# A change to a kernel

A Trainium2 kernel in Tile. Each change is traced through the code before it is run; then its result is given, and at the end why.

## The inputs

The reference program's inputs, by name, type and shape:

~~~text
L0_attn_u: float32 [4, 1024, 128]
L0_attn_A_log: float32 [128, 16]
L0_attn_W_x: float32 [96, 128]
L0_attn_W_dt: float32 [128, 64]
L0_attn_b_dt: float32 [128]
L0_attn_D_param: float32 [128]
L0_ffn_w_router: float32 [8, 128]
L0_ffn_w_up: float32 [8, 512, 128]
L0_ffn_b_up: float32 [8, 512]
L0_ffn_w_down: float32 [8, 128, 512]
L0_ffn_b_down: float32 [8, 128]
L1_attn_w_lin: float32 [496, 128]
L1_ffn_Wqkv: float32 [6, 128, 3072]
L1_ffn_q_scale: float32 [6, 64]
L1_ffn_k_scale: float32 [6, 64]
L1_ffn_Wo: float32 [6, 1024, 128]
L1_ffn_ln_g: float32 [6, 128]
L1_ffn_ln_b: float32 [6, 128]
L1_ffn_W1: float32 [6, 128, 682]
L1_ffn_b1: float32 [6, 682]
L1_ffn_W2: float32 [6, 341, 128]
L1_ffn_b2: float32 [6, 128]
~~~

## The kernel

This version passes the check below. Parts that the changes do not touch are left out, as marked.

~~~python
from contextlib import ExitStack
import numpy as np
import concourse.bass as bass
import concourse.tile as tile
from concourse import mybir
# ... lines 6 to 11 stand in the diff
PSUM = bass.MemoryType.PSUM
P = 128
NB, SEQ, D = 4, 1024, 128
NT = NB * SEQ
NTILE = NT // P
TPB = SEQ // P
BLK = 512
NBLK = NT // BLK
STATE, RANK = 16, 64
NEXP, UP = 8, 512
NUC = UP // P
# ... lines 23 to 52 stand in the diff
        return ps1.tile([P, 512], F32, tag="ps1", name=name)
    def banks(name):
        return ps2.tile([P, 2, 512], F32, tag="ps2", name=name)
    def layernorm(dst, src, n):
        st = small.tile([P, n, 6], F32, tag="st", name="st")
        mv = small.tile([P, n, 2], F32, tag="mv", name="mv")
        rs = small.tile([P, n], F32, tag="rs", name="rs")
        for g in range(n):
# ... lines 61 to 67 stand in the diff
            )
    def transpose4(name, pieces):
        ps = bank(name)
        v = ps.rearrange("p (g f) -> p g f", g=4)
        for g, piece in enumerate(pieces):
            p, m = piece.shape
            nc.tensor.transpose(v[:m, g, :p], piece, ident[:p, :p])
        return v
    def outer_norm_T(pool, dst, name):
        for blk in range(NBLK):
            xn = pool.tile([P, 4, D], F32, tag="xn", name=f"{name}_xn")
            layernorm(xn, x[:, 4 * blk : 4 * blk + 4, :], 4)
            ps = transpose4(f"{name}_T", [xn[:, g, :] for g in range(4)])
            nc.scalar.copy(dst(blk), ps.rearrange("p g f -> p (g f)"))
    def add_normed(pool, blk, yT, name):
        ps = transpose4(f"{name}_b", [yT[:, g * P : (g + 1) * P] for g in range(4)])
        yn = pool.tile([P, 4, D], F32, tag="xn", name=f"{name}_yn")
# ... lines 85 to 100 stand in the diff
    with tc.tile_pool(name="m1", bufs=1) as one, tc.tile_pool(name="m2", bufs=2) as two, tc.tile_pool(
        name="m3", bufs=3
    ) as three:
        wx = one.tile([P, RANK + 2 * STATE], F32, name="wx")
        wdt = one.tile([RANK, D], F32, name="wdt")
        bdt = one.tile([P, 1], F32, name="bdt")
        dpar = one.tile([P, 1], F32, name="dpar")
        a_neg = one.tile([P, STATE], F32, name="a_neg")
        for t, k in ((wx, "W_xT"), (wdt, "W_dtT"), (bdt, "b_dt"), (dpar, "D_param"), (a_neg, "A_log")):
            dma(out=t, in_=io[k])
        nc.scalar.activation(a_neg, a_neg, AF.Exp)
        nc.vector.tensor_scalar(a_neg, a_neg, -1.0, None, ALU.mult)
        wrep = one.tile([P, 2 * STATE, P], F32, name="wrep")
        nc.vector.tensor_copy(wrep, wx[:, RANK:, None].to_broadcast([P, 2 * STATE, P]))
        uT = one.tile([P, NT], F32, name="uT")
        dt = one.tile([P, NT], F32, name="dt")
        ex = one.tile([P, NT], F32, name="ex")
        outer_norm_T(two, lambda blk: uT[:, blk * BLK : (blk + 1) * BLK], "m")
        for blk in range(NBLK):
            sl = slice(blk * BLK, (blk + 1) * BLK)
            pr = bank("pr")
            nc.tensor.matmul(pr[:RANK, :], wx[:, :RANK], uT[:, sl], start=True, stop=True)
            dtr = two.tile([RANK, BLK], F32, name="dtr")
            nc.scalar.copy(dtr, pr[:RANK, :])
            pz = bank("pz")
            nc.tensor.matmul(pz, wdt, dtr, start=True, stop=True)
            za = two.tile([P, BLK], F32, name="za")
            nc.scalar.activation(za, pz, AF.Abs, bias=bdt)
            nc.scalar.activation(ex[:, sl], za, AF.Exp, scale=-1.0)
            nc.vector.tensor_scalar(dt[:, sl], pz, bdt, 0.0, ALU.add, ALU.max)
        for b in range(NB):
            sl = slice(b * SEQ, (b + 1) * SEQ)
            w = two.tile([P, SEQ], F32, name="w")
            lw = two.tile([P, SEQ], F32, name="lw")
            nc.vector.tensor_scalar(w, ex[:, sl], 1.0, None, ALU.add)
            nc.scalar.activation(lw, w, AF.Ln)
            nc.vector.scalar_tensor_tensor(w, w, -1.0, ex[:, sl], ALU.add, ALU.subtract)
            nc.gpsimd.tensor_tensor(out=lw, in0=lw, in1=w, op=ALU.subtract)
            nc.gpsimd.tensor_tensor(out=dt[:, sl], in0=dt[:, sl], in1=lw, op=ALU.add)
        for b in range(NB):
            sl = slice(b * SEQ, (b + 1) * SEQ)
            dtu = two.tile([P, SEQ], F32, name="dtu")
            nc.gpsimd.tensor_tensor(out=dtu, in0=dt[:, sl], in1=uT[:, sl], op=ALU.mult)
            y = two.tile([P, SEQ], F32, name="y")
            def spread(n, name):
                ps = banks(name)
                for j in range(2):
                    nc.tensor.matmul(
                        ps[:, j, :],
                        wrep[:, n, :],
                        uT[:, b * SEQ + j * BLK : b * SEQ + (j + 1) * BLK],
# ... lines 152 to 154 left out
                return ps.rearrange("p j f -> p (j f)")
            for n in range(STATE):
                ab = three.tile([P, SEQ], F32, name="ab")
                nc.scalar.activation(ab, dt[:, sl], AF.Exp, scale=a_neg[:, n : n + 1])
                h = three.tile([P, SEQ], F32, name="h")
                db = three.tile([P, SEQ], F32, name="db")
                nc.vector.tensor_tensor(out=db, in0=spread(n, "bsel"), in1=dtu, op=ALU.mult)
                nc.vector.tensor_tensor_scan(h, ab, db, 0.0, ALU.mult, ALU.add)
                hc = y if n == 0 else db
                nc.vector.tensor_tensor(out=hc, in0=spread(STATE + n, "csel"), in1=h, op=ALU.mult)
                if n:
                    nc.gpsimd.tensor_tensor(out=y, in0=y, in1=hc, op=ALU.add)
            nc.vector.scalar_tensor_tensor(y, uT[:, sl], dpar, y, ALU.mult, ALU.add)
            for j in range(2):
                add_normed(two, 2 * b + j, y[:, j * BLK : (j + 1) * BLK], "m")
def moe(tc, io, banks, bank, outer_norm_T, add_normed, transpose4, ident):
    nc = tc.nc
    dma = nc.sync.dma_start
    with tc.tile_pool(name="e1", bufs=1) as one, tc.tile_pool(name="e2", bufs=2) as two, tc.tile_pool(
        name="e3", bufs=4
    ) as four:
        wr = one.tile([P, NEXP], F32, name="wr")
        bup = one.tile([P, NEXP, NUC], F32, name="bup")
        bdn = one.tile([NEXP, D], F32, name="bdn")
        wup = one.tile([P, NEXP, UP], F32, name="wup")
        wdn = one.tile([P, NEXP, NUC, D], F32, name="wdn")
        for t, k in ((wr, "w_rT"), (bup, "b_upT"), (bdn, "b_dn")):
            dma(out=t, in_=io[k])
        for e in range(NEXP):
            dma(out=wup[:, e, :], in_=io["w_upT"][:, e, :])
            dma(out=wdn[:, e, :, :], in_=io["w_dnT"][:, e, :, :])
        xT = one.tile([P, NT], F32, name="xT")
        outer_norm_T(two, lambda blk: xT[:, blk * BLK : (blk + 1) * BLK], "e")
        pl = bank("pl")[:, : NTILE * NEXP].rearrange("p (t e) -> p t e", e=NEXP)
        for t in range(NTILE):
            nc.tensor.matmul(pl[:, t, :], xT[:, t * P : (t + 1) * P], wr, start=True, stop=True)
        lg = one.tile([P, NTILE, NEXP], F32, name="lg")
        nc.vector.tensor_copy(lg, pl)
        rank = one.tile([P, NEXP], F32, name="rank")
        for e in range(NEXP):
            nc.gpsimd.memset(rank[:, e : e + 1], float(NEXP - e))
        full = [P, NTILE, NEXP]
        gates = one.tile(full, F32, name="gates")
        top = one.tile([P, 2, NTILE], F32, name="top")
        best = one.tile([P, NTILE], F32, name="best")
        hot = [one.tile(full, F32, name=f"hot{i}") for i in range(2)]
        for i in range(2):
            nc.vector.tensor_reduce(out=top[:, i, :], in_=lg, op=ALU.max, axis=AX.X)
            nc.vector.tensor_tensor(
                out=hot[i], in0=lg, in1=top[:, i, :, None].to_broadcast(full), op=ALU.is_equal
            )
            nc.vector.tensor_tensor(
                out=hot[i], in0=hot[i], in1=rank[:, None, :].to_broadcast(full), op=ALU.mult
            )
            nc.vector.tensor_reduce(out=best, in_=hot[i], op=ALU.max, axis=AX.X)
            nc.vector.tensor_tensor(
                out=hot[i],
                in0=rank[:, None, :].to_broadcast(full),
# ... lines 213 to 215 left out
            if i == 0:
                nc.vector.tensor_scalar(gates, hot[0], -2.0 * 1.5e38, 1.5e38, ALU.mult, ALU.add)
                nc.vector.tensor_scalar(gates, gates, 2.0, None, ALU.mult)
                nc.vector.tensor_tensor(out=lg, in0=lg, in1=gates, op=ALU.min)
        ed = one.tile([P, NTILE], F32, name="ed")
        wgt = one.tile([P, 2, NTILE], F32, name="wgt")
        nc.vector.tensor_tensor(out=ed, in0=top[:, 1, :], in1=top[:, 0, :], op=ALU.subtract)
        nc.scalar.activation(ed, ed, AF.Exp)
        nc.vector.tensor_scalar(best, ed, 1.0, None, ALU.add)
        nc.vector.reciprocal(wgt[:, 0, :], best)
        nc.vector.tensor_tensor(out=wgt[:, 1, :], in0=ed, in1=wgt[:, 0, :], op=ALU.mult)
        for i in range(2):
            nc.vector.tensor_tensor(
                out=hot[i], in0=hot[i], in1=wgt[:, i, :, None].to_broadcast(full), op=ALU.mult
            )
        nc.vector.tensor_tensor(out=gates, in0=hot[0], in1=hot[1], op=ALU.add)
        gT = one.tile([NEXP, NT], F32, name="gT")
        for q in range(NBLK):
            ps = transpose4("gTp", [gates[:, 4 * q + g, :] for g in range(4)])
            nc.scalar.copy(
                gT[:, q * BLK : (q + 1) * BLK], ps[:NEXP].rearrange("p g f -> p (g f)")
            )
        sel = one.tile([NEXP, NEXP, P], F32, name="sel")
        nc.vector.tensor_copy(sel, ident[:NEXP, :NEXP, None].to_broadcast([NEXP, NEXP, P]))
        for blk in range(NBLK):
            sl = slice(blk * BLK, (blk + 1) * BLK)
            py = banks("py")[:, 0, :]
            nc.tensor.matmul(py, bdn, gT[:, sl], start=True, stop=False)
            def down(e, uc, hg):
                last = e == NEXP - 1 and uc == NUC - 1
                nc.tensor.matmul(py, wdn[:, e, uc, :], hg, start=False, stop=last)
            waiting = []
            for e in range(NEXP):
                pg = bank("pg")
                nc.tensor.matmul(pg, sel[:, e, :], gT[:, sl], start=True, stop=True)
                gb = two.tile([P, BLK], F32, name="gb")
                nc.scalar.copy(gb, pg)
                for uc in range(NUC):
                    pu = bank("pu")
                    nc.tensor.matmul(
                        pu, wup[:, e, uc * P : (uc + 1) * P], xT[:, sl], start=True, stop=True
                    )
                    hg = four.tile([P, BLK], F32, name="hg")
                    nc.scalar.activation(hg, pu, AF.Gelu, bias=bup[:, e, uc : uc + 1])
                    nc.vector.tensor_tensor(out=hg, in0=hg, in1=gb, op=ALU.mult)
                    waiting.append((e, uc, hg))
                    if len(waiting) > 2:
                        down(*waiting.pop(0))
            for w in waiting:
                down(*w)
            yT = two.tile([P, BLK], F32, name="yT")
            nc.scalar.copy(yT, py)
            add_normed(two, blk, yT, "e")
def dynconv(tc, io, banks, bank, outer_norm_T, add_normed, ident):
    nc = tc.nc
    dma = nc.sync.dma_start
    with tc.tile_pool(name="c1", bufs=1) as one, tc.tile_pool(name="c2", bufs=2) as two:
        wl = one.tile([P, CH * CK], F32, name="wl")
        dma(out=wl, in_=io["w_linT"])
        row = PADL + SEQ
        xp = one.tile([P, NB, row], F32, name="xp")
        nc.gpsimd.memset(xp[:, :, :PADL], 0.0)
        outer_norm_T(
            two,
            lambda blk: xp[:, blk // 2, PADL + (blk % 2) * BLK : PADL + (blk % 2 + 1) * BLK],
            "c",
        )
        for blk in range(NBLK):
            b = blk // 2
            yT = two.tile([P, BLK], F32, name="yT")
            for g in range(4):
                t0 = (blk % 2) * BLK + g * P
                pw = bank("pw")
                nc.tensor.matmul(
                    pw[:, : CH * CK], xp[:, b, PADL + t0 : PADL + t0 + P], wl, start=True, stop=True
                )
                pv = pw[:, : CH * CK].rearrange("p (h k) -> p h k", k=CK)
                mx = two.tile([P, CH], F32, name="mx")
                nc.vector.tensor_reduce(out=mx, in_=pv, op=ALU.max, axis=AX.X)
                ew = two.tile([P, CH, CK], F32, name="ew")
                nc.vector.tensor_tensor(
                    out=ew, in0=pv, in1=mx[:, :, None].to_broadcast([P, CH, CK]), op=ALU.subtract
                )
                nc.scalar.activation(ew, ew, AF.Exp)
                sm = two.tile([P, CH], F32, name="sm")
                nc.vector.tensor_reduce(out=sm, in_=ew, op=ALU.add, axis=AX.X)
                nc.vector.reciprocal(sm, sm)
                nc.vector.tensor_tensor(
                    out=ew, in0=ew, in1=sm[:, :, None].to_broadcast([P, CH, CK]), op=ALU.mult
                )
                wr = two.tile([P, CK, CH, CR], F32, name="wr")
                for r in range(CR):
                    eng = nc.gpsimd if r % 4 == 0 else nc.scalar
                    copy = eng.tensor_copy if r % 4 == 0 else eng.copy
                    copy(wr[:, :, :, r], ew.rearrange("p h k -> p k h"))
                pr = two.tile([P, CK, P], F32, name="pr")
                for k0 in range(0, CK, 8):
                    n = min(8, CK - k0)
                    pb = banks("pb").rearrange("p j (k f) -> p (j k) f", f=P)
                    for k in range(n):
                        nc.tensor.transpose(
                            pb[:, k, :], wr[:, k0 + k].rearrange("p h r -> p (h r)"), ident
                        )
                    nc.vector.tensor_tensor(
                        out=pr[:, k0 : k0 + n, :],
                        in0=pb[:, :n, :],
                        in1=window(xp[:, b, :], t0 + k0, n, P),
                        op=ALU.mult,
                    )
                nc.vector.tensor_reduce(
                    out=yT[:, g * P : (g + 1) * P],
                    in_=pr.rearrange("p k f -> p f k"),
                    op=ALU.add,
# ... lines 329 to 584 stand in the diff
    inv_freq = (f(1.0) / f(10000.0) ** (half / f(DH))).astype(f)
    t = np.arange(SEQ, dtype=f)
    fr = t[:, None] * inv_freq[None, :]
    base = (half + f(0.4 * DH)) / f(1.4 * DH)
    sc = base[None, :] ** ((t - f(SEQ // 2)) / f(WIN // 2))[:, None]
    cos, sin = np.cos(fr), np.sin(fr)
    rows = []
    for s in (f(8.0) * sc, f(1.0) / sc):
        rows.append(np.concatenate([cos * s, cos * s], -1))
        rows.append(np.concatenate([-sin * s, sin * s], -1))
# ... lines 595 to 605 stand in the diff
    swap = lambda a: np.concatenate([a[:, DH // 2 :], a[:, : DH // 2]], -1)
    return {
        "u": c(i["L0_attn_u"]),
        "A_log": c(i["L0_attn_A_log"]),
        "W_xT": c(i["L0_attn_W_x"].T),
        "W_dtT": c(i["L0_attn_W_dt"].T),
        "b_dt": c(i["L0_attn_b_dt"][:, None]),
        "D_param": c(i["L0_attn_D_param"][:, None]),
        "w_rT": c(i["L0_ffn_w_router"].T),
        "w_upT": c(i["L0_ffn_w_up"].transpose(2, 0, 1)),
        "b_upT": c(i["L0_ffn_b_up"].reshape(NEXP, NUC, P).transpose(2, 0, 1)),
# ... lines 617 to 623 stand in the diff
        "ln_bT": c(i["L1_ffn_ln_b"].T),
        "W1": c(i["L1_ffn_W1"]),
        "b1T": c(i["L1_ffn_b1"].T),
        "W2": c(i["L1_ffn_W2"]),
        "b2T": c(i["L1_ffn_b2"].T),
        "rot": rotary(),
        "mask": band(),
    }
def kernel(**inputs):
    import concourse.bacc as bacc
    from concourse.bass_utils import run_bass_kernel_spmd
    nc = bacc.Bacc("TRN2", target_bir_lowering=False, num_devices=1)
    given = layouts({k: np.asarray(v) for k, v in inputs.items()})
    arrays = {f"in_{k}": a for k, a in given.items()}
    io = {
        k: nc.dram_tensor(f"in_{k}", a.shape, mybir.dt.from_np(a.dtype), kind="ExternalInput").ap()
        for k, a in given.items()
    }
    out = nc.dram_tensor("out_0", (NB, SEQ, D), F32, kind="ExternalOutput").ap()
    with tile.TileContext(nc) as tc:
        sandwich(tc, io, out)
    r = run_bass_kernel_spmd(nc, [arrays], core_ids=[0])
    return r.results[0]["out_0"]
~~~

## The check

Each version is built for the chip and then run in the instruction-level simulator with its race detector on. The run must end, and the outputs must be finite and agree with the reference within bounds. A version can fail by a data race, a semaphore race, a deadlock, NaN or inf, wrong values, a read of memory that it has not written, or a refusal by the build. The simulator fills memory that was never written with NaN and refuses most reads of bytes that still belong to an earlier tile. Tile gives a tile its slot at its first write; tiles of one tag take their slots in the order in which the code first writes them, while other ready work may be reordered; a deadlock over slots is found when the kernel is built. The race detector takes semaphore waits and drains, with what follows from them, as order. Queue order serves between TensorE's matmuls and transposes, except in the row-tile case below; on another engine it does not order a compute instruction's write after an earlier compute instruction's read, whatever the distance. It also counts as data races, when nothing orders them, two engines on one PSUM bank and 32-partition quadrant, reads included; two matmuls from different row tiles of one tiling mode into one bank and quadrant; and two Pool instructions in which different Q7 cores both read or both write the same 16 partitions, the cores being counted from each operand's start partition. A wait on an engine's compute instruction covers its earlier compute instructions. Most reads of SBUF or PSUM bytes last written under another tensor's name are refused, padding included.

## Change 1, to the kernel above

~~~diff
--- before.py
+++ after.py
@@ -6,6 +6,7 @@
 from concourse.masks import make_identity
 from concourse._compat import with_exitstack
 F32 = mybir.dt.float32
+BF16 = mybir.dt.bfloat16
 AF = mybir.ActivationFunctionType
 ALU = mybir.AluOpType
 AX = mybir.AxisListType
@@ -23,30 +24,33 @@
 CH, CK, CR = 16, 31, 8
 PADL = CK - 1
 DEPTH, HEADS, DH, WIN = 6, 16, 64, 32
+PRE = 3 * WIN
 INNER = HEADS * DH
 DI = 341
-KC = 96
 EPS = 1e-5
-BIG = 3.0e38
+BIG = 1.0e30
 DI_CHUNKS = [(0, 128), (128, 128), (256, 85)]
 def window(ap, first, n_outer, n_inner):
     base = ap[:, first : first + 1]
     return bass.AP(base.tensor, base.offset, [list(base.ap[0]), [1, n_outer], [1, n_inner]])
 @with_exitstack
-def sandwich(ctx: ExitStack, tc: tile.TileContext, io: dict, out: bass.AP, stages=(1, 2, 3, 4)):
+def sandwich(ctx: ExitStack, tc: tile.TileContext, io: dict, out: bass.AP):
     nc = tc.nc
     dma = nc.sync.dma_start
     const = ctx.enter_context(tc.tile_pool(name="const", bufs=1))
     small = ctx.enter_context(tc.tile_pool(name="small", bufs=4))
-    ps1 = ctx.enter_context(tc.tile_pool(name="ps1", bufs=4, space=PSUM))
-    ps2 = ctx.enter_context(tc.tile_pool(name="ps2", bufs=2, space=PSUM))
+    front = ctx.enter_context(ExitStack())
+    ps1 = front.enter_context(tc.tile_pool(name="ps1", bufs=4, space=PSUM))
+    ps2 = front.enter_context(tc.tile_pool(name="ps2", bufs=2, space=PSUM))
     ident = const.tile([P, P], F32, name="ident")
     make_identity(nc, ident)
-    mhalf = const.tile([P, HEADS], F32, name="mhalf")
+    mhalf = const.tile([P, 2, HEADS], F32, name="mhalf")
     nc.gpsimd.memset(mhalf, -0.5)
-    x = const.tile([P, NTILE, D], F32, name="x")
+    x = front.enter_context(tc.tile_pool(name="xp", bufs=1)).tile([P, NTILE, D], F32, name="x")
     xin = io["u"].rearrange("b (t p) d -> p (b t) d", p=P)
     xout = out.rearrange("b (t p) d -> p (b t) d", p=P)
+    dram = ctx.enter_context(tc.tile_pool(name="dram", bufs=1, space=bass.MemoryType.DRAM))
+    kept = [dram.tile([P, 4, D], F32, name=f"kept{blk}") for blk in range(NBLK)]
     for b in range(NB):
         dma(out=x[:, b * TPB : (b + 1) * TPB, :], in_=xin[:, b * TPB : (b + 1) * TPB, :])
     def bank(name):
@@ -61,7 +65,7 @@
             nc.vector.bn_stats(out=st[:, g, :], in_=src[:, g, :])
             nc.vector.bn_aggr(out=mv[:, g, :], in_=st[:, g, :])
         nc.vector.tensor_scalar(rs, mv[:, :, 1], EPS, None, ALU.add)
-        nc.gpsimd.tensor_tensor(out=rs, in0=rs, in1=mhalf[:, :n], op=ALU.pow)
+        nc.gpsimd.tensor_tensor(out=rs, in0=rs, in1=mhalf[:, 0, :n], op=ALU.pow)
         for g in range(n):
             nc.vector.tensor_scalar(
                 dst[:, g, :], src[:, g, :], mv[:, g, 0:1], rs[:, g : g + 1], ALU.subtract, ALU.mult
@@ -85,16 +89,13 @@
         layernorm(yn, ps, 4)
         xs = x[:, 4 * blk : 4 * blk + 4, :]
         nc.gpsimd.tensor_tensor(out=xs, in0=xs, in1=yn, op=ALU.add)
-    if 1 in stages:
-        mamba(tc, io, banks, bank, outer_norm_T, add_normed)
-    if 2 in stages:
-        moe(tc, io, banks, bank, outer_norm_T, add_normed, transpose4, ident)
-    if 3 in stages:
-        dynconv(tc, io, banks, bank, outer_norm_T, add_normed, ident)
-    if 4 in stages:
-        transformer(tc, io, banks, bank, outer_norm_T, add_normed, transpose4, layernorm, small, mhalf)
-    for b in range(NB):
-        dma(out=xout[:, b * TPB : (b + 1) * TPB, :], in_=x[:, b * TPB : (b + 1) * TPB, :])
+    mamba(tc, io, banks, bank, outer_norm_T, add_normed)
+    moe(tc, io, banks, bank, outer_norm_T, add_normed, transpose4, ident)
+    dynconv(tc, io, banks, bank, outer_norm_T, add_normed, ident)
+    for blk in range(NBLK):
+        dma(out=kept[blk], in_=x[:, 4 * blk : 4 * blk + 4, :])
+    front.close()
+    transformer(tc, io, small, ident, mhalf, kept, xout, layernorm)
 def mamba(tc, io, banks, bank, outer_norm_T, add_normed):
     nc = tc.nc
     dma = nc.sync.dma_start
@@ -329,256 +330,337 @@
                     axis=AX.X,
                 )
             add_normed(two, blk, yT, "c")
-def transformer(tc, io, banks, bank, outer_norm_T, add_normed, transpose4, layernorm, small, mhalf):
+def transformer(tc, io, small, ident, mhalf, kept, xout, layernorm):
     nc = tc.nc
     dma = nc.sync.dma_start
-    with tc.tile_pool(name="t1", bufs=1) as one, tc.tile_pool(name="t2", bufs=2) as two:
-        hT = one.tile([P, NB, SEQ], F32, name="hT")
-        outer_norm_T(two, lambda blk: hT[:, blk // 2, (blk % 2) * BLK : (blk % 2 + 1) * BLK], "t")
-        tab = one.tile([P, 4, TPB, DH], F32, name="tab")
-        scl = one.tile([P, DEPTH, 4, DH], F32, name="scl")
-        mask = one.tile([P, 2, KC], F32, name="mask")
+    HALF = P // 2
+    with tc.tile_pool(name="t1", bufs=1) as one, tc.tile_pool(name="t2", bufs=2) as two, tc.tile_pool(
+        name="t3", bufs=3
+    ) as three, tc.tile_pool(name="q1", bufs=2, space=PSUM) as q1, tc.tile_pool(
+        name="q2", bufs=3, space=PSUM
+    ) as q2:
+        def bank(name):
+            return q1.tile([P, 512], F32, tag="q1", name=name)
+        def banks(name):
+            return q2.tile([P, 2, 512], F32, tag="q2", name=name)
+        COLS = PRE + SEQ + 2 * WIN + 2
+        hs = [one.tile([P, NB, COLS], F32, name=f"hs{k}") for k in range(2)]
+        for k in range(2):
+            nc.gpsimd.memset(hs[k][:, :, : PRE + 1], 0.0)
+            nc.gpsimd.memset(hs[k][:, :, PRE + SEQ :], 0.0)
+        def halves(k, b, c0, n):
+            return [
+                (slice(0, HALF), hs[k][:HALF, b, PRE + c0 : PRE + c0 + n]),
+                (slice(HALF, P), hs[k][HALF:, b, PRE + c0 + 1 : PRE + c0 + 1 + n]),
+            ]
+        mask = one.tile([P, 2, 64], BF16, name="mask")
+        identb = one.tile([P, P], BF16, name="identb")
+        nc.vector.tensor_copy(identb, ident)
         lng = one.tile([P, DEPTH], F32, name="lng")
         lnb = one.tile([P, DEPTH], F32, name="lnb")
         b1 = one.tile([P, 2, 3, DEPTH], F32, name="b1")
         b2 = one.tile([P, DEPTH], F32, name="b2")
-        for t, k in ((tab, "rot"), (mask, "mask"), (lng, "ln_gT"), (lnb, "ln_bT"), (b2, "b2T")):
+        maskf = one.tile([P, 2, 64], F32, name="maskf")
+        for t, k in ((maskf, "mask"), (lng, "ln_gT"), (lnb, "ln_bT"), (b2, "b2T")):
             dma(out=t, in_=io[k])
-        dma(
-            out=scl.rearrange("p l s d -> p (l s d)"),
-            in_=io["qk_scale"].rearrange("l s d -> (l s d)").partition_broadcast(P),
-        )
+        nc.vector.tensor_copy(mask, maskf)
         for g in range(2):
             for k, (c0, m) in enumerate(DI_CHUNKS):
                 dma(out=b1[:m, g, k, :], in_=io["b1T"][g * DI + c0 : g * DI + c0 + m, :])
+        def transpose4(name, pieces):
+            ps = bank(name)
+            v = ps.rearrange("p (g f) -> p g f", g=4)
+            for g, piece in enumerate(pieces):
+                nc.tensor.transpose(v[:, g, :], piece, ident)
+            return v
+        for blk in range(NBLK):
+            xn = two.tile([P, 4, D], F32, tag="xn", name="t_xn")
+            xs = two.tile([P, 4, D], F32, tag="ge", name="t_x")
+            dma(out=xs, in_=kept[blk])
+            layernorm(xn, xs, 4)
+            ps = transpose4("t_T", [xn[:, g, :] for g in range(4)])
+            flat = ps.rearrange("p g f -> p (g f)")
+            for rows, dst in halves(0, blk // 2, (blk % 2) * BLK, BLK):
+                nc.scalar.copy(dst, flat[rows])
         def weights(l):
-            wqkv = two.tile([P, 3 * INNER], F32, tag="wqkv", name=f"wqkv{l}")
-            wo = two.tile([P, INNER // P, D], F32, tag="wo", name=f"wo{l}")
+            wqk = two.tile([P, 2 * INNER], F32, tag="wqk", name=f"wqk{l}")
+            wvwo = two.tile([P, 2, INNER // P, D], F32, tag="zT", name=f"wvwo{l}")
+            wv, wo = wvwo[:, 0], wvwo[:, 1]
+            wvo = two.tile([P, 2, INNER // P, D], F32, tag="wvo", name=f"wvo{l}")
             w1 = two.tile([P, 2 * DI], F32, tag="w1", name=f"w1_{l}")
             w2 = two.tile([P, 3, D], F32, tag="w2", name=f"w2_{l}")
-            for s in range(3):
+            for s in range(2):
                 dma(
-                    out=wqkv[:, s * INNER : (s + 1) * INNER],
+                    out=wqk[:, s * INNER : (s + 1) * INNER],
                     in_=io["Wqkv"][l, :, s * INNER : (s + 1) * INNER],
                 )
+            dma(out=wv, in_=io["WvT"][l])
             dma(out=wo, in_=io["Wo"][l].rearrange("(k p) d -> p k d", p=P))
             dma(out=w1, in_=io["W1"][l])
             dma(out=w2[:, :2, :], in_=io["W2"][l, : 2 * P].rearrange("(k p) d -> p k d", p=P))
             dma(out=w2[: DI - 2 * P, 2, :], in_=io["W2"][l, 2 * P :])
+            for j in range(2):
+                ps = banks("vo")
+                for a in range(4):
+                    for e in range(2):
+                        rows = slice(e * 64, (e + 1) * 64)
+                        nc.tensor.matmul(
+                            ps[:, e, a * P : (a + 1) * P],
+                            wv[rows, 4 * j + a, :],
+                            wo[rows, 4 * j + a, :],
+                            start=True,
+                            stop=True,
+                        )
+                nc.scalar.copy(
+                    wvo[:, :, 4 * j : 4 * j + 4, :].rearrange("p e a d -> p e (a d)"), ps
+                )
             rot = two.tile([P, 4, TPB, DH], F32, tag="rot", name=f"rot{l}")
+            scl = two.tile([P, 4, DH], F32, tag="scl", name=f"scl{l}")
+            dma(out=rot, in_=io["rot"])
+            dma(
+                out=scl.rearrange("p s d -> p (s d)"),
+                in_=io["qk_scale"][l].rearrange("s d -> (s d)").partition_broadcast(P),
+            )
             for s in range(4):
                 nc.gpsimd.tensor_tensor(
                     out=rot[:, s],
-                    in0=tab[:, s],
-                    in1=scl[:, l, s, None, :].to_broadcast([P, TPB, DH]),
+                    in0=rot[:, s],
+                    in1=scl[:, s, None, :].to_broadcast([P, TPB, DH]),
                     op=ALU.mult,
                 )
-            return wqkv, wo, w1, w2, rot
-        def shifted(b):
-            xs = two.tile([P, WIN + SEQ], F32, tag="xs", name="xs")
-            half = P // 2
-            nc.gpsimd.memset(xs[:, : WIN + 1], 0.0)
-            nc.scalar.copy(xs[:half, WIN:], hT[:half, b, :])
-            nc.gpsimd.tensor_copy(xs[half:, WIN + 1 :], hT[half:, b, : SEQ - 1])
-            return xs
-        def project(xs, t, w):
-            wqkv, rot = w[0], w[4]
-            lhs = xs[:, WIN + t * P : WIN + (t + 1) * P]
+            return wqk, wvo, w1, w2, rot
+        full = [P, HEADS, DH]
+        half = [P, HEADS, DH // 2]
+        def project(b, t, w):
+            wqk, rot = w[0], w[4]
+            lhs = hs[0][:, b, PRE + t * P : PRE + (t + 1) * P]
             rs = []
+            ss = small.tile([P, 2, HEADS], F32, tag="ss", name="ss")
             for s in range(2):
                 ps = banks("qk")
                 for j in range(2):
                     nc.tensor.matmul(
                         ps[:, j, :],
                         lhs,
-                        wqkv[:, s * INNER + j * 512 : s * INNER + (j + 1) * 512],
+                        wqk[:, s * INNER + j * 512 : s * INNER + (j + 1) * 512],
                         start=True,
                         stop=True,
                     )
                 pv = ps.rearrange("p j (h d) -> p (j h) d", d=DH)
-                sq = two.tile([P, HEADS, DH], F32, tag="sq", name="sq")
+                sq = three.tile(full, F32, tag="sq", name="sq")
                 nc.scalar.activation(sq, pv, AF.Square)
-                ss = small.tile([P, HEADS], F32, tag="ss", name="ss")
-                nc.vector.tensor_reduce(out=ss, in_=sq, op=ALU.add, axis=AX.X)
-                nc.vector.tensor_scalar(ss, ss, 1e-24, None, ALU.max)
-                nc.gpsimd.tensor_tensor(out=ss, in0=ss, in1=mhalf, op=ALU.pow)
-                r = two.tile([P, HEADS, DH], F32, tag="r", name="r")
-                full = [P, HEADS, DH]
-                half = [P, HEADS, DH // 2]
+                nc.vector.tensor_reduce(out=ss[:, s, :], in_=sq, op=ALU.add, axis=AX.X)
+                r = two.tile(full, F32, tag=f"r{s}", name="r")
+                rb = three.tile(full, F32, tag="sq", name="rb")
                 cos, sin = rot[:, 2 * s, t, None, :], rot[:, 2 * s + 1, t, None, :]
                 nc.vector.tensor_tensor(out=r, in0=pv, in1=cos.to_broadcast(full), op=ALU.mult)
                 for lo, hi in ((0, DH // 2), (DH // 2, 0)):
                     nc.vector.tensor_tensor(
-                        out=sq[:, :, lo : lo + DH // 2],
+                        out=rb[:, :, lo : lo + DH // 2],
                         in0=pv[:, :, hi : hi + DH // 2],
                         in1=sin[:, :, lo : lo + DH // 2].to_broadcast(half),
                         op=ALU.mult,
                     )
-                nc.vector.tensor_tensor(out=r, in0=r, in1=sq, op=ALU.add)
+                nc.gpsimd.tensor_tensor(out=r, in0=r, in1=rb, op=ALU.add)
+                rs.append(r)
+            nc.vector.tensor_scalar(ss, ss, 1e-24, None, ALU.max)
+            nc.gpsimd.tensor_tensor(out=ss, in0=ss, in1=mhalf, op=ALU.pow)
+            for s in range(2):
                 nc.gpsimd.tensor_tensor(
-                    out=r, in0=r, in1=ss[:, :, None].to_broadcast(full), op=ALU.mult
-                )
-                rs.append(r)
-            v = two.tile([KC, 2, INNER], F32, tag="v", name="v")
-            for c in range(2):
-                for j in range(2):
-                    pv = bank("pv")
-                    nc.tensor.matmul(
-                        pv[:KC, :],
-                        xs[:, t * P + c * 64 : t * P + c * 64 + KC],
-                        wqkv[:, 2 * INNER + j * 512 : 2 * INNER + (j + 1) * 512],
-                        start=True,
-                        stop=True,
-                    )
-                    nc.scalar.copy(v[:, c, j * 512 : (j + 1) * 512], pv[:KC, :])
-            return rs, v
+                    out=rs[s], in0=rs[s], in1=ss[:, s, :, None].to_broadcast(full), op=ALU.mult
+                )
+            return rs
         def turn(rs, prev_k):
             qT = two.tile([P, 8, P], F32, tag="qT", name="qT")
             kT = two.tile([P, 8, WIN + P], F32, tag="kT", name="kT")
             for r, dst in zip(rs, (qT, kT[:, :, WIN:])):
                 rp = r.rearrange("p (a e) d -> p a (e d)", e=2)
-                for j in range(2):
-                    pt = transpose4("qkT", [rp[:, 4 * j + g, :] for g in range(4)])
-                    nc.scalar.copy(dst[:, 4 * j : 4 * j + 4, :], pt)
+                pt = banks("qkT").rearrange("p j (a f) -> p (j a) f", f=P)
+                for a in range(8):
+                    nc.tensor.transpose(pt[:, a, :], rp[:, a, :], ident)
+                nc.scalar.copy(dst, pt)
             if prev_k is None:
                 nc.gpsimd.memset(kT[:, :, :WIN], 0.0)
             else:
                 nc.gpsimd.tensor_copy(kT[:, :, :WIN], prev_k[:, :, P:])
             return qT, kT
         def scores(t, qT, kT):
-            ats = []
-            for g in range(2):
-                ps = banks("sim")
-                sv = ps[:, :, : 4 * KC].rearrange("p e (a k) -> p e a k", k=KC)
-                for a in range(4):
+            ps = banks("sim")
+            sv = ps.rearrange("p e (a k) -> p e a k", k=2 * WIN)
+            m = mask[:, 0 if t == 0 else 1, None, :].to_broadcast([P, 8, 2 * WIN])
+            for e in range(2):
+                nc.tensor.matmul(sv[:, e], identb, m, start=True, stop=False, skip_group_check=True)
+            for a in range(8):
+                for c in range(4):
                     for e in range(2):
-                        for c in range(2):
-                            nc.tensor.matmul(
-                                sv[c * 64 : (c + 1) * 64, e, a, :],
-                                qT[e * 64 : (e + 1) * 64, 4 * g + a, c * 64 : (c + 1) * 64],
-                                kT[e * 64 : (e + 1) * 64, 4 * g + a, c * 64 : c * 64 + KC],
-                                start=True,
-                                stop=True,
-                            )
-                full = [P, 8, KC]
-                at = two.tile(full, F32, tag="at", name="at", bufs=3)
-                m = mask[:, 0 if t == 0 else 1, None, :]
-                for e in range(2):
-                    nc.vector.tensor_tensor(
-                        out=at[:, 4 * e : 4 * e + 4, :],
-                        in0=sv[:, e],
-                        in1=m.to_broadcast([P, 4, KC]),
-                        op=ALU.min,
-                    )
-                mx = small.tile([P, 8], F32, tag="mx", name="mx")
-                nc.vector.tensor_reduce(out=mx, in_=at, op=ALU.max, axis=AX.X)
-                nc.vector.tensor_tensor(
-                    out=at, in0=at, in1=mx[:, :, None].to_broadcast(full), op=ALU.subtract
-                )
-                nc.scalar.activation(at, at, AF.Exp)
-                sm = small.tile([P, 8], F32, tag="sm", name="sm")
-                nc.vector.tensor_reduce(out=sm, in_=at, op=ALU.add, axis=AX.X)
-                nc.vector.reciprocal(sm, sm)
-                nc.gpsimd.tensor_tensor(
-                    out=at, in0=at, in1=sm[:, :, None].to_broadcast(full), op=ALU.mult
-                )
-                ats.append(at)
-            return ats
-        def mix(b, t, w, ats, v):
-            wo = w[1]
-            oT = two.tile([P, 8, P], F32, tag="oT", name="oT")
-            for g in range(2):
-                aT = two.tile([KC, 8, P], F32, tag="aT", name="aT")
-                for e in range(2):
-                    pt = transpose4("aTp", [ats[g][:, 4 * e + a, :] for a in range(4)])
-                    nc.scalar.copy(aT[:, 4 * e : 4 * e + 4, :], pt[:KC])
-                po = bank("po").rearrange("p (a i) -> p a i", i=P)
-                for a in range(4):
+                        rows = slice(e * 64, (e + 1) * 64)
+                        cols = slice(c * WIN, (c + 1) * WIN)
+                        nc.tensor.matmul(
+                            sv[cols, e, a, :],
+                            qT[rows, a, cols],
+                            kT[rows, a, c * WIN : (c + 2) * WIN],
+                            start=False,
+                            stop=True,
+                            skip_group_check=True,
+                        )
+            mx = small.tile([P, 2, 8], F32, tag="mx", name="mx")
+            nc.vector.tensor_reduce(
+                out=mx.rearrange("p e a -> p (e a)"),
+                in_=ps.rearrange("p e (a k) -> p (e a) k", k=2 * WIN),
+                op=ALU.max,
+                axis=AX.X,
+            )
+            at = three.tile([P, 8, 2, 2 * WIN], F32, tag="at", name="at")
+            nc.vector.tensor_tensor(
+                out=at.rearrange("p a e k -> p e a k"),
+                in0=sv,
+                in1=mx[:, :, :, None].to_broadcast([P, 2, 8, 2 * WIN]),
+                op=ALU.subtract,
+            )
+            av = at.rearrange("p a e k -> p (a e) k")
+            nc.scalar.activation(av, av, AF.Exp)
+            sm = small.tile([P, HEADS], F32, tag="sm", name="sm")
+            nc.vector.tensor_reduce(out=sm, in_=av, op=ALU.add, axis=AX.X)
+            nc.vector.reciprocal(sm, sm)
+            nc.gpsimd.tensor_tensor(
+                out=av, in0=av, in1=sm[:, :, None].to_broadcast([P, HEADS, 2 * WIN]), op=ALU.mult
+            )
+            return at
+        def windows(b, t, chunks):
+            px = bank("px").rearrange("p (c f) -> p c f", f=P)
+            for i, c in enumerate(chunks):
+                c0 = PRE + t * P + (c - 1) * WIN
+                nc.tensor.transpose(px[:, i, :], hs[0][:, b, c0 : c0 + P], ident)
+            xw = three.tile([P, 4, P], F32, tag="xw", name="xw")
+            n = len(chunks)
+            nc.scalar.copy(xw[:, 4 - n :, :], px[:, :n, :])
+            return xw
+        def mix(b, t, w, at, before):
+            wvo = w[1]
+            xw = windows(b, t, range(4))
+            if before is None:
+                before = windows(b, t, (-2, -1))
+            pt = banks("aTp").rearrange("p j (a f) -> p (j a) f", f=P)
+            for a in range(8):
+                nc.tensor.transpose(pt[:, a, :], at[:, a].rearrange("p e k -> p (e k)"), ident)
+            aT = two.tile([P, 8, P], F32, tag="aT", name="aT")
+            nc.scalar.copy(aT, pt)
+            zT = two.tile([P, 2, 4, 8, WIN], F32, tag="zT", name="zT")
+            for j in range(2):
+                pz = banks("z").rearrange("p e (c a q) -> p e c a q", c=2, a=8)
+                for i in range(2):
+                    c = 2 * j + i
                     for e in range(2):
-                        head = 8 * g + 2 * a + e
-                        for c in range(2):
-                            nc.tensor.matmul(
-                                po[e * 64 : (e + 1) * 64, a, c * 64 : (c + 1) * 64],
-                                v[:, c, head * DH : (head + 1) * DH],
-                                aT[:, 4 * e + a, c * 64 : (c + 1) * 64],
-                                start=True,
-                                stop=True,
-                            )
-                nc.scalar.copy(oT[:, 4 * g : 4 * g + 4, :], po)
+                        rows = slice(e * 64, (e + 1) * 64)
+                        nc.tensor.matmul(
+                            pz[:, e, i],
+                            (xw if e == 0 else xw if c > 1 else before)[rows, (c + 2 * e) % 4, :],
+                            aT[rows, :, c * WIN : (c + 1) * WIN],
+                            start=True,
+                            stop=True,
+                        )
+                nc.scalar.copy(
+                    zT[:, :, 2 * j : 2 * j + 2].rearrange("p e c a q -> p e (c a q)"),
+                    pz.rearrange("p e c a q -> p e (c a q)"),
+                )
             py = bank("py")
             for a in range(8):
-                nc.tensor.matmul(py[:, :P], wo[:, a, :], oT[:, a, :], start=a == 0, stop=a == 7)
-            dst = hT[:, b, t * P : (t + 1) * P]
-            nc.vector.tensor_tensor(out=dst, in0=py[:, :P], in1=dst, op=ALU.add)
-        def attention(b, w, between):
-            xs = shifted(b)
-            rs, v = project(xs, 0, w)
-            qT, kT = turn(rs, None)
-            for t in range(TPB):
-                ats = scores(t, qT, kT)
-                this_v = v
-                if t + 1 < TPB:
-                    rs, v = project(xs, t + 1, w)
-                mix(b, t, w, ats, this_v)
-                next(between, None)
-                if t + 1 < TPB:
-                    qT, kT = turn(rs, kT)
-        def feedforward(b, l, w):
+                for e in range(2):
+                    nc.tensor.matmul(
+                        py[:, :P],
+                        wvo[:, e, a, :],
+                        zT[:, e, :, a, :],
+                        start=a + e == 0,
+                        stop=a + e == 8,
+                    )
+            for (rows, src), (_, dst) in zip(halves(0, b, t * P, P), halves(1, b, t * P, P)):
+                nc.vector.tensor_tensor(out=dst, in0=py[rows, :P], in1=src, op=ALU.add)
+            return xw
+        def feedforward(b, j, l, w):
             w1, w2 = w[2], w[3]
-            xs = shifted(b)
-            xns = []
-            for j in range(2):
-                c0 = WIN + j * BLK
-                ps = transpose4("fT", [xs[:, c0 + g * P : c0 + (g + 1) * P] for g in range(4)])
-                xn = two.tile([P, 4, D], F32, tag="xn", name="fxn")
-                layernorm(xn, ps, 4)
-                xns.append(xn)
-                yield
-            for j in range(2):
-                pt = transpose4("fB", [xns[j][:, g, :] for g in range(4)])
-                xT = two.tile([P, BLK], F32, tag="xT", name="fxT")
-                nc.scalar.activation(
-                    xT,
-                    pt.rearrange("p g f -> p (g f)"),
-                    AF.Identity,
-                    bias=lnb[:, l : l + 1],
-                    scale=lng[:, l : l + 1],
-                )
-                prods = []
-                for k, (u0, m) in enumerate(DI_CHUNKS):
-                    pg = bank("pg")
-                    nc.tensor.matmul(pg[:m], w1[:, DI + u0 : DI + u0 + m], xT, start=True, stop=True)
-                    ge = two.tile([P, BLK], F32, tag="ge", name="ge")
-                    nc.scalar.activation(ge[:m], pg[:m], AF.Gelu, bias=b1[:m, 1, k, l : l + 1])
-                    pa = bank("pa")
-                    nc.tensor.matmul(pa[:m], w1[:, u0 : u0 + m], xT, start=True, stop=True)
-                    pd = two.tile([P, BLK], F32, tag="pd", name="pd", bufs=3)
-                    nc.vector.scalar_tensor_tensor(
-                        pd[:m], pa[:m], b1[:m, 0, k, l : l + 1], ge[:m], ALU.add, ALU.mult
-                    )
-                    prods.append(pd)
-                yield
-                py = bank("fy")
-                for k, (u0, m) in enumerate(DI_CHUNKS):
-                    nc.tensor.matmul(py, w2[:m, k, :], prods[k][:m], start=k == 0, stop=k == 2)
-                dst = hT[:, b, j * BLK : (j + 1) * BLK]
-                nc.vector.scalar_tensor_tensor(dst, py, b2[:, l : l + 1], dst, ALU.add, ALU.add)
-        w = weights(0)
-        between = iter(())
-        for l in range(DEPTH):
-            ahead = None
-            for b in range(NB):
-                attention(b, w, between)
-                for _ in between:
-                    pass
-                if b == 0 and l + 1 < DEPTH:
-                    ahead = weights(l + 1)
-                between = feedforward(b, l, w)
-            w = ahead
-        for _ in between:
-            pass
+            c0 = PRE + j * BLK
+            ps = transpose4("fT", [hs[1][:, b, c0 + g * P : c0 + (g + 1) * P] for g in range(4)])
+            xn = two.tile([P, 4, D], F32, tag="xn", name="fxn")
+            layernorm(xn, ps, 4)
+            yield
+            pt = transpose4("fB", [xn[:, g, :] for g in range(4)])
+            xT = two.tile([P, BLK], F32, tag="xT", name="fxT")
+            nc.scalar.activation(
+                xT,
+                pt.rearrange("p g f -> p (g f)"),
+                AF.Identity,
+                bias=lnb[:, l : l + 1],
+                scale=lng[:, l : l + 1],
+            )
+            prods = []
+            for k, (u0, m) in enumerate(DI_CHUNKS):
+                pg = bank("pg")
+                nc.tensor.matmul(pg[:m], w1[:, DI + u0 : DI + u0 + m], xT, start=True, stop=True)
+                ge = two.tile([P, BLK], F32, tag="ge", name="ge")
+                nc.scalar.activation(ge[:m], pg[:m], AF.Gelu, bias=b1[:m, 1, k, l : l + 1])
+                pa = bank("pa")
+                nc.tensor.matmul(pa[:m], w1[:, u0 : u0 + m], xT, start=True, stop=True)
+                pd = two.tile([P, BLK], F32, tag="pd", name="pd", bufs=3)
+                nc.vector.scalar_tensor_tensor(
+                    pd[:m], pa[:m], b1[:m, 0, k, l : l + 1], ge[:m], ALU.add, ALU.mult
+                )
+                prods.append(pd)
+            yield
+            py = bank("fy")
+            for k, (u0, m) in enumerate(DI_CHUNKS):
+                nc.tensor.matmul(py, w2[:m, k, :], prods[k][:m], start=k == 0, stop=k == 2)
+            for (rows, src), (_, dst) in zip(halves(1, b, j * BLK, BLK), halves(0, b, j * BLK, BLK)):
+                nc.vector.scalar_tensor_tensor(
+                    dst, py[rows], b2[rows, l : l + 1], src, ALU.add, ALU.add
+                )
+        tiles = [(l, b, t) for l in range(DEPTH) for b in range(NB) for t in range(TPB)]
+        ws = {0: weights(0)}
+        pending = []
+        projected, attended = {}, {}
+        prev_k = None
+        seen = [None]
+        def ahead(i):
+            if i < len(tiles):
+                l, b, t = tiles[i]
+                projected[i] = project(b, t, ws[l])
+        def finish(i):
+            l, b, t = tiles[i]
+            seen[0] = mix(b, t, ws[l], attended.pop(i), seen[0] if t else None)
+            if t % 4 == 3:
+                pending.append(feedforward(b, t // 4, l, ws[l]))
+        ahead(0)
+        ahead(1)
+        for i, (l, b, t) in enumerate(tiles):
+            if (b, t) == (1, 0) and l + 1 < DEPTH:
+                ws[l + 1] = weights(l + 1)
+            qT, kT = turn(projected.pop(i), prev_k if t else None)
+            prev_k = kT
+            attended[i] = scores(t, qT, kT)
+            if i:
+                finish(i - 1)
+            ahead(i + 2)
+            if pending:
+                try:
+                    next(pending[0])
+                except StopIteration:
+                    pending.pop(0)
+        finish(len(tiles) - 1)
+        for f in pending:
+            for _ in f:
+                pass
         for blk in range(NBLK):
-            add_normed(two, blk, hT[:, blk // 2, (blk % 2) * BLK : (blk % 2 + 1) * BLK], "t")
+            ps = banks("t_b")[:, :, : 4 * HALF].rearrange("p e (g f) -> p e g f", g=4)
+            for g in range(4):
+                for e, (rows, src) in enumerate(halves(0, blk // 2, (blk % 2) * BLK + g * P, P)):
+                    nc.tensor.transpose(ps[:, e, g, :], src, ident[rows, rows])
+            yn = two.tile([P, 4, D], F32, tag="xn", name="t_yn")
+            for e in range(2):
+                nc.scalar.copy(yn[:, :, e * HALF : (e + 1) * HALF], ps[:, e])
+            layernorm(yn, yn, 4)
+            xs = two.tile([P, 4, D], F32, tag="ge", name="t_x")
+            dma(out=xs, in_=kept[blk])
+            nc.gpsimd.tensor_tensor(out=yn, in0=yn, in1=xs, op=ALU.add)
+            dma(out=xout[:, 4 * blk : 4 * blk + 4, :], in_=yn)
 def rotary():
     f = np.float32
     half = np.arange(0, DH, 2, dtype=f)
@@ -595,11 +677,11 @@
     t4 = np.stack(rows).astype(f)
     return np.ascontiguousarray(t4.reshape(4, TPB, P, DH).transpose(2, 0, 1, 3))
 def band():
-    i = (np.arange(P) % 64)[:, None]
-    j = np.arange(KC)[None, :]
+    i = (np.arange(P) % WIN)[:, None]
+    j = np.arange(2 * WIN)[None, :]
     ok = (j >= i) & (j <= i + WIN)
-    first = ok & ((np.arange(P)[:, None] >= 64) | (j >= WIN))
-    return np.where(np.stack([first, ok], 1), np.float32(BIG), np.float32(-BIG)).astype(np.float32)
+    first = ok & ((np.arange(P)[:, None] >= WIN) | (j >= WIN))
+    return np.where(np.stack([first, ok], 1), np.float32(0.0), np.float32(-BIG)).astype(np.float32)
 def layouts(i):
     c = np.ascontiguousarray
     qs, ks = i["L1_ffn_q_scale"], i["L1_ffn_k_scale"]
@@ -617,7 +699,10 @@
         "w_dnT": c(i["L0_ffn_w_down"].reshape(NEXP, D, NUC, P).transpose(3, 0, 2, 1)),
         "b_dn": c(i["L0_ffn_b_down"]),
         "w_linT": c(i["L1_attn_w_lin"].T),
-        "Wqkv": c(i["L1_ffn_Wqkv"]),
+        "Wqkv": c(i["L1_ffn_Wqkv"][:, :, : 2 * INNER]),
+        "WvT": c(
+            i["L1_ffn_Wqkv"][:, :, 2 * INNER :].reshape(DEPTH, D, INNER // P, P).transpose(0, 3, 2, 1)
+        ),
         "qk_scale": c(np.stack([qs, swap(qs), ks, swap(ks)], 1)),
         "Wo": c(i["L1_ffn_Wo"]),
         "ln_gT": c(i["L1_ffn_ln_g"].T),
~~~

### Trace

1. Hunks in order.
- `BF16`, `PRE = 96`, `BIG = 1e30`; `KC` removed.
- `sandwich`: `ps1`, `ps2` and `x` go under `front`; `mhalf` is [P,2,16]; DRAM tiles `kept`; `front.close()` precedes `transformer`.
- `transformer`: PSUM pools `q1` (2×1 bank) and `q2` (3×2 banks); `hs[0..1]` of [P,4,1186]; `halves`; bf16 `mask`, `identb`; `weights` forms `wvo`; new `project`, `turn`, `scores`, `windows`, `mix`; `feedforward` per block; a pipelined main loop; an epilogue from `kept`.
- `band`: [P,2,64], additive. `layouts`: `Wqkv` cut, `WvT` added.

2. Pools. `front` closes `xp`, `ps2`, `ps1` in reverse order. `dram` is entered later but lies in another memory. After the close, `q1` takes 2 banks and `q2` takes 6, which is 8 of 8.

3. SBUF bytes per partition.
- `t1`: `hs` 2×18976 = 37952; `mask` 256, `identb` 256, `lng`, `lnb`, `b2` 32 each, `b1` 160, `maskf` 512. Sum 39232.
- `t2`, one buffer: xn 2048, ge 2048, wqk 8192, zT 8192, wvo 8192, w1 2752, w2 1536, rot 8192, scl 1024, r0 and r1 8192, qT 4096, kT 5120, aT 4096, xT 2048. Sum 65728, twice 131456; `pd` 3×2048 = 6144.
- `t3`: 3×(4096+4096+2048) = 30720.
- `const` 640. `small` ×4: st 96, mv 32, rs 32, ss 128, mx 64, sm 64 = 416, so 1664.

The total is 209856. The Trainium skill's page "SBUF — State Buffer" gives about 208 KiB usable, which leaves about 3,000 spare. The fit depends on `x` (16 KiB) being freed, which `front.close()` does.

4. Unwritten columns of `hs`. The memsets cover columns 0..96 and 1120..1185. `halves` writes low rows 96..1119 and high rows 97..1120, so every column has a writer in both halves. High column 96 stays 0, which gives the token shift at t=0. `windows` reads from c0 = 96−96 = 0 (c=−2, t=0) up to 96+896+64+128 = 1184 < 1186 (c=3, t=7).

5. `wvo`. Row tile e=0 writes `ps[:, 0]` and e=1 writes `ps[:, 1]`, which are different banks. Earlier column groups survive, since `start=True` clears bits and not data. `WvT[l]` is [p,k,d], so `wv[rows,k].T @ wo[rows,k]` is Wv·Wo of head 2k+e. The view `"p e a d -> p e (a d)"` merges a (step 128) with d, which is contiguous. Tag `zT` is shared with `wvwo`. `wvwo` is released after the `vo` matmuls, which need only a `q2` slot whose holders were written earlier, so no cycle forms.

6. `scores` accumulation. The mask matmul uses K=128, M=128 and writes `sv[:, e]`, 8×64 = 512 columns, with `start=True`. The Trainium skill's page "PSUM — Partial Sum Buffer" says such a matmul clears the bank's bits on its quadrants and sets them on the columns it writes. All four quadrants and all columns are set, so the `start=False` matmuls add once each. Is there a row-tile race? Bank e receives the full-array mask matmul and then K=64 matmuls from row tile e alone. The check counts only different row tiles of one tiling mode in one bank. The outputs start at partitions 0/32/64/96. A query always keeps j = i+32 unmasked, and −1e30 is finite in bf16, so the max is finite. `mx` is reduced and broadcast in (e,a) order; `sm` uses (a,e) on `av` in both places.

7. `mix` indices. After the transpose, `aT` has partition e·64+k, where key k of chunk c is token t·128+(c−1)·32+k.
- e=0: `xw[0:64, c]` starts at column (c−1)·32, which matches.
- e=1 needs rows 64..127 of window c−2, since (c−3)·32+64 = (c−1)·32.
- c=2,3: index (c+2)%4 = 0,1 of `xw`, which matches.
- c=0,1: index 2,3 of `before`. The previous tile's windows 2,3 equal this tile's windows −2,−1. At t=0, `windows(b,t,(-2,-1))` writes `xw[:, 2:]`, and only those two are read.

`pz[:, e, i]` keeps each row tile in its own bank, 256 columns each. In `py`, `start` falls on (0,0), and `a + e == 8` only on (7,1). The moving operand `zT[:, e, :, a, :]` runs (c,q), which is token order. The residual reads low token n at 96+n and high token n at 97+n, and writes to `hs[1]`.

8. Does `feedforward` overwrite `hs[0]` before attention has read it? Each generator needs three `next` calls, and the third writes. FF(b,0) is appended in `finish` at t=3, in iteration i = 8b+4. Its calls fall at 8b+4, 8b+5 and 8b+6, each after `finish(i-1)`. The write at 8b+6 covers low columns 96..607 and high columns 97..608.
- `mix` t=4 reads from 96+512−32 = 576, traced at 8b+5, before the write.
- `mix` t=5 (iteration 8b+6, also before `next`) reads from 704.
- t=6 reads from 832, and `before` comes from `seen`.
- `project` t=4 reads column 608 at iteration 8b+2.

FF(b,1) writes at 8b+10, after `mix` t=7 at 8b+8. FF(b,0) reads `hs[1]` columns 96..607 at 8b+4, directly after `finish` of t=3 writes them. FF(b,1) needs high column 608 (from t=3) and columns up to 1119, written by 8b+8. The queue is empty before each new append.

9. Across layers. Project (l+1,b,0) is traced at index 32+8b−2, and FF(l,b,1) wrote at 8b+10. For b=3 that is 54 against 34. `weights(l+1)` at 32l+8 precedes its first use at 32l+30. With two buffers it waits on layer l−1's slots, last read by FF at 32l+2.

10. Slots.
- `r0`, `r1` (2 buffers): `turn(i)` reads projection i before `ahead(i+2)` writes, so two are live.
- `sq` (3): four tiles per `project`, each read at once.
- `at` (3): two live. `xw` (3): at most three at t=0, the stale one already read.
- `kT` (2): the previous and the new one.
- `xn`: one held across a yield, with no other user inside the main loop. `pd` (3): read at the third step, before the next generator starts.
- `ge`, `q1`, `q2`: every tile is consumed within its own function.

11. Operands. The GpSimd instructions touch SBUF only, from partition 0, apart from broadcasts along free dimensions. The half-row DVE ops have one SBUF tensor input; `b2[rows]` and `src` start on the same partition. In the epilogue, `src` is [64,128] with `ident[rows, rows]`, giving [128,64], and row tile e goes to bank e. `layernorm(yn, yn, 4)` takes its statistics before it writes. The mask operand has a step-0 dimension; the Trainium skill does not say whether TensorE accepts that on the moving side, and this stays open.

12. Weighing. No certain fault was found. The riskiest new access is FF's write into `hs[0]`, closed by the write falling at the third `next` call, after `mix` t=4. The remaining risks are a build refusal (3 KiB of SBUF margin, the broadcast moving operand, the pool closing order) and the mixed tiling in `sim`. The forecast is a pass.

Verdict before the run: it passes the check (chance of passing: 66 in 100).

### Result

The version passed the check. It also gave the right result on a Trainium2 chip.

## Why change 1 passed

A near version failed with a data race:

~~~text
PsumBankConflict: PSUM bank conflict (core 0): PE WRITE(t_b_43928) and the earlier PE WRITE(t_b_43928) both use PSUM bank 0, partitions 0-31, and nothing orders them: the earlier instruction is PE instruction #26937 and engine PE is only synchronized with PE instructions through #26933. PSUM collision: two Tensor Engine matmuls from different row tiles (stationary operands at SBUF partitions 0 and 64, tiling mode 64x128) write the same PSUM bank quadrant (partitions 0-127 and 0-127) without ordering. The PE array runs different row tiles of one tiling mode concurrently; on trn2 this is NRT error 1004 (PSUM_COLLISION) at 4 or more fp32 columns per matmul and silently wrong sums at 1-2 columns [cut]
~~~

From that version to this one:

~~~diff
--- before.py
+++ after.py
@@ -650,11 +650,12 @@
                 pass
         for blk in range(NBLK):
-            ps = bank("t_b")
-            v = ps.rearrange("p (g f) -> p g f", g=4)
+            ps = banks("t_b")[:, :, : 4 * HALF].rearrange("p e (g f) -> p e g f", g=4)
             for g in range(4):
-                for rows, src in halves(0, blk // 2, (blk % 2) * BLK + g * P, P):
-                    nc.tensor.transpose(v[:, g, rows], src, ident[rows, rows])
+                for e, (rows, src) in enumerate(halves(0, blk // 2, (blk % 2) * BLK + g * P, P)):
+                    nc.tensor.transpose(ps[:, e, g, :], src, ident[rows, rows])
             yn = two.tile([P, 4, D], F32, tag="xn", name="t_yn")
-            layernorm(yn, v, 4)
+            for e in range(2):
+                nc.scalar.copy(yn[:, :, e * HALF : (e + 1) * HALF], ps[:, e])
+            layernorm(yn, yn, 4)
             xs = two.tile([P, 4, D], F32, tag="ge", name="t_x")
             dma(out=xs, in_=kept[blk])
~~~

The riskiest place is the epilogue. `halves` hands out two sources, `hs[k][:HALF, ...]` and `hs[k][HALF:, ...]`, so the two transposes of each g start at SBUF partitions 0 and 64. These are different row tiles of one tiling mode.

The rule comes from the message and agrees with the Trainium skill's page "PSUM — Partial Sum Buffer": different row tiles of one tiling mode may not write one bank and quadrant at once, and TensorE queue order does not keep them apart.

The near version took one bank, `ps = bank("t_b")`, and wrote `v[:, g, rows]` for both halves. The columns differed, but bank and partitions 0-127 were the same. The message names `t_b_43928` twice, bank 0, partitions 0 and 64, mode 64x128; the pair is likely two consecutive calls of that transpose line.

This version takes `banks("t_b")` and writes `ps[:, e, g, :]`. Half e fills 4×64 = 256 columns of bank e alone, so no bank sees two row tiles. The two `nc.scalar.copy` calls rejoin the halves in `yn`, and `layernorm(yn, yn, 4)` reads SBUF.

The same index protects the other half-row matmuls: `ps[:, e, a * P : (a + 1) * P]`, `sv[cols, e, a, :]` and `pz[:, e, i]`. The right result on the chip comes from the chip run itself.

The trace in hindsight. Step 11 decided it: "row tile e goes to bank e". Steps 5, 6 and 7 closed the same risk elsewhere. Step 12 ranked the `hs[0]` write riskiest, not this.

- Step 8: "The queue is empty before each new append" holds to the end. The last FF(b,0) is appended at i=188, its third `next` call at i=190 pops it, and `finish(191)` appends the last FF(b,1) after the loop.
- Step 9: "last read by FF at 32l+2" holds: 8·3+10+32(l−1).

The result settles the SBUF fit, the step-0 mask operand, the pool closing order and the mixed tiling in `sim`.

To carry over. Where a change splits matmuls or PE transposes into operands starting at SBUF partitions 0 and 64, check that each half writes its own PSUM bank; disjoint columns of one bank and quadrant do not avoid the collision.
